# A change to a kernel

A Trainium2 kernel in raw Bass. Each change is traced through the code before it is run; then its result is given, and at the end why.

## The inputs

From the reference program:

~~~python
kernel_name = 'mk_gps_d1_gnn_r8_5b1157'
~~~

The reference program's inputs, by name, type and shape:

~~~text
x: float32 [1250, 768]
src: int32 [40000]
dst: int32 [40000]
edge_type_3: int32 [40000]
L0_gnn_W1: float32 [3, 768, 768]
L0_gnn_q1: float32 [768, 4]
L0_gnn_k1: float32 [768, 4]
L0_gnn_b1: float32 [768]
L0_gnn_W2: float32 [3, 768, 768]
L0_gnn_q2: float32 [768, 1]
L0_gnn_k2: float32 [768, 1]
L0_gnn_b2: float32 [768]
L0_mix_W_qkv: float32 [768, 2304]
L0_mix_b_qkv: float32 [2304]
L0_mix_W_out: float32 [768, 768]
L0_mix_b_out: float32 [768]
L0_ffn_weight_t: int8 [768, 768]
L0_ffn_bias: float32 [768]
~~~

## The kernel

This version passes the check below. Parts that the changes do not touch are left out, as marked.

~~~python
from contextlib import ExitStack
import concourse.bass as bass
from concourse import mybir
F32 = mybir.dt.float32
F16 = mybir.dt.float16
BF16 = mybir.dt.bfloat16
I32 = mybir.dt.int32
I8 = mybir.dt.int8
U16 = mybir.dt.uint16
ALU = mybir.AluOpType
ACT = mybir.ActivationFunctionType
AX = mybir.AxisListType
ds = bass.ds
P = 128
N = 1250
D = 768
E = 40000
# ... lines 18 to 20 left out
K6 = D // P
NB = -(-N // P)
# ... lines 23 to 27 left out
ND = NW * WD
# ... lines 29 to 31 left out
ET = 125
NT = E // ET
NP = NT // 2
# ... lines 35 to 45 left out
WN = 21
NWN = ND // WN
KN = WN * R
QN = NB * KN
QH = QN // 2
NTAB = 64
GN = GW // WN
NG = ND // GW
M2_0 = 1
KEEP = 9856
WT_TILES = 2 * R * K6
PW = 25
OHS = 8
A_STEP = 4096
MAGIC = 12582912.0
def build(nc, x, src, dst, et, W1, q1, k1, b1, W2, q2, k2, b2, Wqkv, bqkv, Wo, bo, wf, bf, W1t, W2t, out):
    ctx = ExitStack()
    with ctx:
        def sem(name):
            return ctx.enter_context(nc.semaphore(name))
        base = 16512
        used = [base]
        def keep(name, shape, dt, size):
            n = size
            for s in shape[1:]:
                n *= s
            t = nc.alloc_sbuf_tensor_at(name, shape, dt, offset=used[0])
            used[0] += -(-n // 32) * 32
            return t
        def place(name, shape, dt, offset):
            return nc.alloc_sbuf_tensor_at(name, shape, dt, offset=base + KEEP + -(-offset // 32) * 32)
# ... lines 77 to 79 left out
        pat = keep("pat", [P, QN], U16, 2)
        iota_l = keep("iota_l", [P, P], F16, 2)
        neg_w = keep("neg_w", [P, NWN], F32, 4)
# ... lines 83 to 85 left out
        stat = keep("stat", [P, 2, 2, 6], F32, 4)
        mv = keep("mv", [P, 2, 2], F32, 4)
        rstd = keep("rstd", [P, 2, 1], F32, 4)
        bq_col = keep("bq_col", [P, K6], F32, 4)
        cst = keep("cst", [P, 4], F32, 4)
        vare = keep("vare", [P, 2, 1], F32, 4)
        fmv = keep("fmv", [P, NDB, 2], F32, 4)
# ... lines 93 to 99 stand in the diff
        wqk2_hi = keep("wqk2_hi", [P, K6, 2 * R], F16, 2)
        wqk2_lo = keep("wqk2_lo", [P, K6, 2 * R], F16, 2)
        codeT = keep("codeT", [P, NT], F32, 4)
        sloT = keep("sloT", [P, NT], F32, 4)
        assert used[0] <= base + KEEP, used
        xt_hi = place("xt_hi", [P, K6, NPAD], F16, 0)
        xt_lo = place("xt_lo", [P, K6, NPAD], F16, 15360)
# ... lines 107 to 130 left out
        bsum = place("bsum", [P, D], F32, 182272)
        b2_bc0 = place("b2_bc0", [P, D], F32, 173056)
        oh_q = place("oh_q", [P, OHS, QN], F16, 190720)
        oh_p = place("oh_p", [P, OHS, P], F16, 200800)
        cb = [place(f"cb{j}", [P, QN], U16, 185344 + 1280 * j) for j in range(2)]
        cc_ = [place(f"cc{j}", [P, QN], U16, 145408 + 1280 * j) for j in range(2)]
        ev = [place(f"ev{j}", [P, CW], F32, 67584 + 1536 * j) for j in range(2)]
        ev2 = [place(f"ev2_{j}", [P, 2, CW], F16, 67584 + 1536 * j) for j in range(2)]
        hn = [place(f"hn{j}", [P, NDB, CW], F32, 72288 + 15360 * j) for j in range(2)]
        kq2 = place("kq2", [2 * R, NPAD], F32, 82944)
        CT = place("CT", [P, NWN, NB, R, WN], U16, 127008)
        assert 127008 + NWN * QN * 2 <= 202900
# ... lines 143 to 149 left out
        e_key = place("e_key", [P, 3, ET], F32, 107328)
        tmm = place("tmm", [P, 3, 2], F32, 108832)
        tbc = place("tbc", [P, 3, 2, NTAB], F32, 108864)
        srow = place("srow", [NTAB, 2, NT], F32, 110400)
        wlo = place("wlo", [NTAB, 2], F32, 112960)
        tix = place("tix", [NTAB, 2, NT], F32, 112992)
# ... lines 156 to 162 stand in the diff
        e_lo = place("e_lo", [P, 3, ET], F32, 121440)
# ... lines 164 to 211 left out
        def scratch(name, shape, dt):
            return nc.dram_tensor(name, shape, dt, kind="Internal").ap()
        acc_d = scratch("acc_d", (NPAD, D), F32)
        xr_d = scratch("xr_d", (H, R, NB, P, HD), F32)
        x2_d = scratch("x2_d", (R, NB, P, 2 * D), F16)
        kq_d = scratch("kq_d", (2 * R * H, NPAD), F32)
# ... lines 218 to 224 stand in the diff
        y_d = scratch("y_d", (ND, D), F32)
        def sub(t, i):
            v = t[:, ds(i, 1)]
# ... lines 228 to 231 left out
        consts_done = sem("consts_done")
# ... lines 233 to 245 left out
        g_done = sem("g_done")
# ... lines 247 to 282 left out
        e_row = sem("e_row")
        e_base = sem("e_base")
        tab_st = sem("tab_st")
        tab_in = sem("tab_in")
        kbc_in = sem("kbc_in")
# ... lines 288 to 293 stand in the diff
        ct_out = [sem(f"ct_out{j}") for j in range(2)]
# ... lines 295 to 350 left out
        def weights_free(eng, c):
            if c < C_Q:
                eng.wait_ge(g_done, NB * (c + 1))
            elif c < C_O:
                eng.wait_ge(q_done, 3 * NRG * (c - C_Q + 1))
            else:
                eng.wait_ge(g_done, NB * (c - 1))
        CH = chunks()
        def w1_segments():
            out, p = [], 0
            while p < NW // 2:
# ... lines 362 to 365 left out
                    q += 1
# ... lines 367 to 380 stand in the diff
        def load_windows(sp, w0, w1, which):
# ... lines 382 to 401 left out
        def store_h(sp, h, parts=(0, 1)):
# ... lines 403 to 430 left out
        def _(sp):
            for a, arr in enumerate((src, dst, et)):
                rows = arr.rearrange("(t e) -> t e", e=ET)
                sp.dma_start(e_int[:, 0:2, a, :], rows[0:2 * P, :].rearrange("(c p) e -> p c e", p=P)).then_inc(e_in, 16)
                sp.dma_start(e_int[0:NT - 2 * P, 2, a, :], rows[2 * P:NT, :]).then_inc(e_in, 16)
            sp.wait_ge(consts_done, 1)
# ... lines 437 to 446 left out
                sp.dma_start(wst[c % 2][:, :, :], CH[c]).then_inc(w_in[c % 2], 16)
# ... lines 448 to 454 stand in the diff
            chunk_load(3)
            for c in range(2):
                if c == 1:
                    chunk_load(4)
                with sp.Fori(0, NB // 2) as ii:
                    store_window(sp, W_K + c * (NB // 2) + ii, cb, 0)
            for c in range(2):
                chunk_load(5 + c)
                with sp.Fori(0, NB // 2) as ii:
# ... lines 464 to 469 stand in the diff
            sp.dma_start(qkn2[:, :, 0:1], q2.rearrange("(k p) h -> p k h", p=P), allow_slow_non_contiguous=True).then_inc(qkn_in, 16)
# ... lines 471 to 475 left out
                sp.dma_start(wt[t % 3][:, :], w[t // K6 % R, t % K6 * P:(t % K6 + 1) * P, :]).then_inc(wt_in[t % 3], 16)
# ... lines 477 to 494 stand in the diff
            sp.dma_start(kq_d[:, :], kq[:, :]).then_inc(kq_st, 16)
            for m in range(2):
# ... lines 497 to 504 stand in the diff
                with sp.Fori(0, NB // 2) as ii:
                    for j in range(2):
                        i = 2 * ii + j
                        sp.wait_ge(g_free, 4 * NB + c * NB + i + 3)
                        sp.dma_start(acc_d[ds(i * P, P), c * CW:(c + 1) * CW], sub(X, i)[:, c * CW:(c + 1) * CW]).then_inc(acc_out, 16)
# ... lines 510 to 519 left out
            for p0, p1, chunk in w1_segments():
                with sp.Fori(p0, p1) as wi:
                    for jw in range(2):
                        w = 2 * wi + jw
                        sp.wait_ge(mb_done, w + 3)
                        sp.dma_start(mb_d[ds(w, 1), :, :].rearrange("o p n -> (o p) n"), mb[jw][0:WK, :]).then_inc(mb_out[jw], 16)
# ... lines 526 to 638 left out
        def _(pool):
            pool.memset(X[:, NB - 1, :], 0.0).then_inc(consts_done, 1)
# ... lines 641 to 646 left out
            pool.memset(V[:, :, :, P:P + 1].rearrange("p b k o -> p (b k) o"), 1.0).then_inc(consts_done, 1)
            pool.wait_ge(consts_done, 2)
            pool.affine_select(out=ident[:, :], in_=ident[:, :], compare_op=ALU.not_equal, fill=1.0, base=0,
                               pattern=[[-1, P]], channel_multiplier=1).then_inc(consts_done, 1)
            pool.wait_ge(consts_done, 3)
            pool.tensor_copy(ident16[:, :], ident[:, :]).then_inc(consts_done, 1)
# ... lines 653 to 655 left out
            pool.affine_select(out=ltri[:, :], in_=ones[0:NTAB, 0:NTAB], compare_op=ALU.is_gt, fill=0.0, base=0,
                               pattern=[[1, NTAB]], channel_multiplier=-1).then_inc(e_const, 1)
# ... lines 658 to 661 left out
            pool.tensor_copy(identb[:, :], ident[:, :]).then_inc(consts_done, 1)
            def w_lo_part(c):
                pool.wait_ge(w_hi_done, c + 1)
                if c >= 2:
                    weights_free(pool, c - 2)
                pool.tensor_tensor(w_lo[c % 2][:, :, :], wst[c % 2][:, :, :], w_hi[c % 2][:, :, :], ALU.subtract).then_inc(w_lo_done, 1)
            def rstd_part(j, n, mean_var, out, rows=P):
                pool.wait_ge(mv_done, n + 1)
                pool.tensor_tensor(vare[0:rows, j, :], mean_var[0:rows, 1:2], cst[0:rows, 0:1], ALU.add).then_inc(vare_done, 1)
                pool.wait_ge(vare_done, n + 1)
                pool.tensor_tensor(out[0:rows, :], vare[0:rows, j, :], cst[0:rows, 1:2], ALU.pow).then_inc(rstd_done, 1)
            with pool.Fori(0, NB // 2) as ii:
                for j in range(2):
# ... lines 675 to 689 stand in the diff
            for n in range(K6 * NRG):
                g, p6 = n // K6, n % K6
                pool.wait_ge(y_hi, n + 1)
                pool.tensor_tensor(yt_lo[:, p6, g * RG:(g + 1) * RG], yv[n % 2][:, :], yt_hi[:, p6, g * RG:(g + 1) * RG],
                                   ALU.subtract).then_inc(y_lo, 1)
            w_lo_part(C_X)
# ... lines 696 to 698 left out
            pool.wait_ge(g_done, 12 * NB)
# ... lines 700 to 713 left out
            pool.wait_ge(g_done, 18 * NB)
            for r in range(1, R):
                pool.memset(x2[r][:, :, 2 * D:2 * D + 1], 1.0).then_inc(one_done, 1)
            for g in range(NG):
                for r in range(R):
                    with pool.Fori(0, NB // 2) as ss:
                        for j in range(2):
# ... lines 721 to 723 left out
                            pool.tensor_tensor(pl2[j][:, 0:GW], p2[j][:, :], ph2[j][:, 0:GW], ALU.subtract).then_inc(plo_done, 1)
# ... lines 725 to 730 left out
            for b in range(NDB):
                pool.wait_ge(f_step, 3 * b + 1)
                pool.tensor_tensor(fx[0:DB, b, :], fx[0:DB, b, :], bf_bc[0:DB, :], ALU.add).then_inc(fb_done, 1)
        @block.scalar
        def _(act):
# ... lines 736 to 742 left out
            with act.Fori(0, NB // 2) as ii:
                for j in range(2):
                    for hf in range(2):
                        n = 2 * (2 * ii + j) + hf
                        act.wait_ge(tr_done, n + 1)
                        act.activation(xt_hi[:, 3 * hf:3 * hf + 3, ds((2 * ii + j) * P, P)],
                                       ps[:, 2 * j + hf, 0:3 * P].rearrange("p (k n) -> p k n", k=3), ACT.Copy).then_inc(th_done, 1)
            act.sem_inc(ct_ev, 1)
            act.sem_inc(ct_out[0], 16)
            act.sem_inc(ct_out[1], 16)
            def window_out(w, bank, stage, u, stored):
# ... lines 754 to 759 stand in the diff
                        n = c * NB + 2 * ii + j
                        act.wait_ge(g_free, n + 3)
                        act.wait_ge(kv_out, n + 1)
                        act.activation(ev_m[j][:, :], ev_t[j][:, :], ACT.Relu, scale=-1.0).then_inc(kv_m, 1)
                        act.wait_ge(kv_m, n + 1)
                        act.activation(ev_m[j][:, :], ev_m[j][:, :], ACT.Exp, scale=-1.0).then_inc(kv_e, 1)
# ... lines 766 to 781 stand in the diff
                        act.wait_ge(q_out, n + 1)
# ... lines 783 to 799 stand in the diff
                if n >= 2:
                    act.wait_ge(y_v, n - 1)
# ... lines 802 to 807 stand in the diff
            act.activation(wqk2_hi[:, :, :], ps[:, 5, 0:K6 * 2 * R].rearrange("p (k n) -> p k n", k=K6), ACT.Copy).then_inc(wqk_step, 1)
# ... lines 809 to 812 left out
            act.activation(kcol_leak[:, :, :], kcol[:, :, :], ACT.Copy, scale=0.2).then_inc(kl_done, 1)
            act.sem_inc(ev_out[0], 16)
            act.sem_inc(ev_out[1], 16)
            act.sem_inc(mb_out[0], 16)
            act.sem_inc(mb_out[1], 16)
            act.sem_inc(mb_done, 2)
            act.sem_inc(mt_tr, 2)
# ... lines 820 to 824 left out
            def xr_part(n, k, j):
                act.wait_ge(ev_out[j], 16 * k + 16)
                act.wait_ge(g_done, 6 * NB + n + 1)
                act.activation(ev[j][:, :], ps[:, 6 + j, 0:CW], ACT.Copy).then_inc(g_free, 1)
            def mask(w, jw):
                act.wait_ge(mt_tr, w + 1)
                act.activation(mt[jw][:, :, :].rearrange("p a (u k) -> p u a k", u=2),
                               CT[:, ds(2 * w, 2), :, :, :].rearrange("p u a r d -> p u a (r d)"),
                               ACT.Relu, bias=cst[:, 3:4], scale=BIG).then_inc(mt_done, 1)
# ... lines 834 to 966 left out
        def _(dve):
# ... lines 968 to 986 left out
            dve.wait_ge(consts_done, 2)
# ... lines 988 to 1008 left out
            dve.wait_ge(consts_done, 5)
            dve.tensor_copy(pat[:, :], patf[:, :]).then_inc(pat_done, 1)
# ... lines 1011 to 1014 left out
            dve.tensor_copy(srow[:, 1, :], ps[0:NTAB, 7, 0:NT]).then_inc(e_row, 1)
            dve.wait_ge(e_const, 1)
            dve.wait_ge(e_row, 1)
            dve.tensor_scalar(wrk[:, :], srow[:, 0, :], wlo[:, 1:2], None, ALU.is_le).then_inc(e_row, 1)
            dve.wait_ge(e_row, 2)
            dve.scalar_tensor_tensor(ovl[:, :], srow[:, 1, :], wlo[:, 0:1], wrk[:, :], ALU.is_ge, ALU.mult).then_inc(e_row, 1)
            dve.wait_ge(e_row, 3)
            dve.scalar_tensor_tensor(srow[:, 0, :], ovl[:, :], -1000.0, tix[:, 1, :], ALU.mult, ALU.add)
            dve.tensor_tensor(srow[:, 1, :], ovl[:, :], tix[:, 0, :], ALU.mult).then_inc(e_row, 1)
            dve.wait_ge(e_row, 4)
            dve.tensor_reduce(tab[:, 3:4], srow[:, 0, :], AX.X, ALU.min)
            dve.tensor_reduce(tab[:, 4:5], srow[:, 1, :], AX.X, ALU.max).then_inc(e_row, 1)
            dve.wait_ge(e_row, 5)
            dve.tensor_scalar(tab[:, 0:1], tab[:, 3:4], float(NP - 3), None, ALU.min).then_inc(e_base, 1)
            dve.wait_ge(e_base, 1)
            dve.tensor_tensor(tab[:, 5:6], tab[:, 4:5], tab[:, 0:1], ALU.subtract).then_inc(e_base, 1)
            dve.wait_ge(e_base, 2)
            dve.tensor_scalar(tab[:, 1:2], tab[:, 5:6], 3.0, None, ALU.max).then_inc(e_row, 1)
            dve.wait_ge(e_tr, 2)
# ... lines 1034 to 1040 stand in the diff
                    dve.bn_stats(stat[0:rows, j, hf, :], src[0:rows, hf * CW:(hf + 1) * CW]).then_inc(st_done, 1)
                dve.wait_ge(st_done, 2 * n + 2)
                dve.memset(tick[:, j:j + 1], 0.0)
                dve.bn_aggr(mean_var[0:rows, :], stat[0:rows, j, :, :].rearrange("p a b -> p (a b)")).then_inc(mv_done, 1)
            def lo_half(i, j, hf):
                dve.wait_ge(th_done, 2 * i + hf + 1)
                dve.tensor_tensor(xt_lo[:, 3 * hf:3 * hf + 3, ds(i * P, P)],
                                  ps[:, 2 * j + hf, 0:3 * P].rearrange("p (k n) -> p k n", k=3),
                                  xt_hi[:, 3 * hf:3 * hf + 3, ds(i * P, P)], ALU.subtract).then_inc(tl_done, 1)
            with dve.Fori(0, NB // 2) as ii:
                for j in range(2):
                    row_stats(sub(X, 2 * ii + j), j, 2 * ii + j, mv[:, j, :])
                for j in range(2):
# ... lines 1054 to 1056 left out
                    dve.tensor_scalar(xn[j][:, :], sub(X, i), mv[:, j, 0:1], rstd[:, j, :], ALU.subtract, ALU.mult).then_inc(ln_done, 1)
# ... lines 1058 to 1060 left out
            dve.sem_inc(oh_free, OHS // 2 - 1)
            def one_hots(w, tile0, count, first):
                with dve.Fori(0, count) as jj:
                    slot = (first + jj) % (OHS // 2) * 2
# ... lines 1065 to 1074 stand in the diff
            dve.wait_ge(bias_in, 64)
            dve.wait_ge(tab_in, 16)
            dve.wait_ge(pat_done, 1)
            count_part(0)
            for c in range(2):
                with dve.Fori(0, NB // 2) as ii:
                    for j in range(2):
                        n = c * NB + 2 * ii + j
                        dve.wait_ge(g_done, n + 1)
                        dve.wait_ge(kv_out, n + 1)
                        dve.tensor_tensor(ev_t[j][:, :], ps[:, 6 + j, 0:CW], bk_bc[:, c * CW:(c + 1) * CW], ALU.add).then_inc(g_free, 1)
                        if j == 0:
                            count_part(W_K + c * (NB // 2) + ii + 1)
                    for j in range(2):
                        n = c * NB + 2 * ii + j
                        dve.wait_ge(kv_e, n + 1)
                        dve.scalar_tensor_tensor(sub(KF, 2 * ii + j)[:, c * CW:(c + 1) * CW], ev_t[j][:, :], 0.0, ev_m[j][:, :],
                                                 ALU.max, ALU.add).then_inc(kv_out, 1)
            for c in range(2):
                with dve.Fori(0, NB // 2) as ii:
                    for j in range(2):
                        i = 2 * ii + j
                        n = (2 + c) * NB + i
                        dve.wait_ge(g_done, n + 1)
# ... lines 1099 to 1104 stand in the diff
            dve.tensor_copy(spread[:, :, :].rearrange("p k (u n) -> p (k u) n", u=2),
                            ident[0:2 * K6, 0:2 * K6].unsqueeze(2).to_broadcast([2 * K6, 2 * K6, P // 2])).then_inc(kvd_done, 1)
            dve.wait_ge(kvd_done, 1)
            for p6 in range(K6):
                o = p6 % 3 * (P + 1)
                for hf in range(2):
                    h0, h1 = 64 * hf, 64 * hf + 64
# ... lines 1112 to 1123 stand in the diff
                        dve.wait_ge(q_out, n + 1)
                        dve.tensor_scalar(q_t[g % 2][:, :], ps[:, g, 0:RG], sub(bq_col, 3 * c + fb), None, ALU.add).then_inc(q_free, 1)
                        if g % 2:
                            for g2 in (g - 1, g):
                                n2 = (3 * c + fb) * NRG + g2
# ... lines 1129 to 1135 stand in the diff
            def invert(g):
                dve.wait_ge(r_step, g + 1)
                dve.reciprocal(rden[:, g * RG:(g + 1) * RG], rden[:, g * RG:(g + 1) * RG]).then_inc(r_step, 1)
            for g in range(NRG):
# ... lines 1140 to 1143 left out
                if g == 0:
                    count_part(W_A)
                for p6 in range(K6):
                    n = K6 * g + p6
# ... lines 1148 to 1155 stand in the diff
            dve.tensor_tensor(wqk2_lo[:, :, :], ps[:, 5, 0:K6 * 2 * R].rearrange("p (k n) -> p k n", k=K6), wqk2_hi[:, :, :],
                              ALU.subtract).then_inc(wqk_step, 1)
            dve.wait_ge(kc_done, 1)
            dve.tensor_copy(kcol[:, :, :], ps[:, 4, 0:NB * 2 * R * H].rearrange("p (i n) -> p i n", i=NB)[:, :, R * H:2 * R * H]).then_inc(kc_free, 1)
            for c in range(2):
                with dve.Fori(0, NB // 2) as ii:
                    for j in range(2):
                        i = 2 * ii + j
                        dve.wait_ge(g_done, 4 * NB + c * NB + i + 1)
                        dve.tensor_tensor(sub(X, i)[:, c * CW:(c + 1) * CW], ps[:, 6 + j, 0:CW], sub(X, i)[:, c * CW:(c + 1) * CW],
                                          ALU.add).then_inc(g_free, 1)
            dve.sem_inc(mk_step, 10)
            dve.wait_ge(kbc_in, 96)
            def maxima(w, jw):
                dve.wait_ge(mb_done, w + 3)
                dve.wait_ge(mk_step, 5 * w + 10)
                for h in range(H):
# ... lines 1173 to 1176 left out
                    dve.tensor_tensor_reduce(out=tt_junk[h % 2][0:WK, :], in0=kbc[0:WK, h, :], in1=mb[jw][0:WK, :], scale=1.0, scalar=2 * BIG,
                                             op0=ALU.subtract, op1=ALU.max, accum_out=mk4[jw][0:WK, h:h + 1]).then_inc(mk_step, 1)
            def keep_maxima(w, jw):
                dve.wait_ge(mk_step, 5 * w + 14)
                dve.tensor_copy(mkt[0:WK, :, ds(w, 1)].rearrange("p h o -> p (h o)"), mk4[jw][0:WK, :]).then_inc(mk_step, 1)
# ... lines 1182 to 1185 left out
            def softmax_tables(t0, nh, tr_count, q_sem, q_count, mr, qr, al, al2, mx, mx2, tq):
# ... lines 1187 to 1191 left out
                for r in range(R):
                    dve.tensor_tensor(al[0:NW, r, :, :].rearrange("p h (u d) -> p h u d", u=2),
                                      mr[0:NW, :, :].rearrange("p h (u r d) -> p h u r d", u=2, r=R)[:, :, :, r, :],
                                      qv[:, r, :, :].rearrange("p h (u d) -> p h u d", u=2), ALU.add).then_inc(t_step, 1)
                dve.wait_ge(t_step, t0 + 4)
                flat = al[0:NW, :, :, :].rearrange("p a b c -> p (a b c)")
                dve.scalar_tensor_tensor(al2[0:NW, :, :, :].rearrange("p a b c -> p (a b c)"), flat, 0.2, flat, ALU.mult, ALU.max).then_inc(t_step, 1)
# ... lines 1199 to 1203 left out
                dve.scalar_tensor_tensor(mx[0:NW, :, :], mx2[0:NW, :, :], 1e-2 * BIG, mx2[0:NW, :, :], ALU.is_gt, ALU.mult).then_inc(t_step, 1)
# ... lines 1205 to 1287 left out
            def group_out(g):
                dve.wait_ge(mm_done, H * R * NB + (g + 1) * R * NB + 2)
                for b in range(2):
                    k = 8 * g + 4 * b
                    bank = 4 * (g % 2) + 2 * b
# ... lines 1293 to 1353 left out
            def block_out(b):
                dve.wait_ge(fb_done, b + 1)
                dve.wait_ge(f_mm, b + 1)
                for hf in range(2):
                    cols = slice(hf * CW, (hf + 1) * CW)
                    dve.scalar_tensor_tensor(fx[0:DB, b, cols], ps[0:DB, 4 + 2 * (b % 2) + hf, 0:CW], 0.02 * 0.01, fx[0:DB, b, cols],
                                             ALU.mult, ALU.add).then_inc(f_out, 1)
# ... lines 1361 to 1365 left out
        def _(pe):
            pe.wait_ge(consts_done, 4)
# ... lines 1368 to 1376 left out
            pe.wait_ge(e_row, 6)
            pe.wait_ge(e_const, 1)
            pe.matmul(ps[0:NTAB, 4, 0:1], ltri[:, :], tab[:, 1:2], start=True, stop=True).then_inc(e_tr, 1)
# ... lines 1380 to 1388 left out
            def product(c, t_hi, t_lo, i, bank):
                hi, lo = w_hi[c % 2], w_lo[c % 2]
                for k in range(K6):
                    a_hi, a_lo = t_hi[:, k, ds(i * P, P)], t_lo[:, k, ds(i * P, P)]
                    pe.matmul(ps[:, bank, 0:CW], a_hi, hi[:, k, :], start=(k == 0), stop=False)
                    pe.matmul(ps[:, bank, 0:CW], a_hi, lo[:, k, :], start=False, stop=False)
# ... lines 1395 to 1403 stand in the diff
                            mm = pe.matmul(ps[:, bank + q, 0:QH], oh_p[0:ET, ds(slot, 1), :].rearrange("p o n -> p (o n)"),
                                             oh_q[0:ET, ds(slot, 1), q * QH:(q + 1) * QH].rearrange("p o n -> p (o n)"),
                                             start=start and u == 0, stop=stop and u == 1, skip_group_check=True)
# ... lines 1407 to 1413 stand in the diff
                tile(count - 1, False, True).then_inc(ct_cnt, 1)
            pe.wait_ge(tab_in, 16)
            for c in range(4):
                pe.wait_ge(w_lo_done, c + 1)
                with pe.Fori(0, NB // 2) as ii:
                    for j in range(2):
                        n = c * NB + 2 * ii + j
# ... lines 1421 to 1431 stand in the diff
                o = p6 % 3 * (P + 1)
                for b in range(NB):
                    rows = P if b < NB - 1 else TAIL
                    last = pe.matmul(ps[:, 4 + p6 // 3, o:o + P + 1], KF[0:rows, b, p6 * P:(p6 + 1) * P], V[0:rows, b, p6, :],
# ... lines 1436 to 1441 stand in the diff
                for k in range(K6):
# ... lines 1443 to 1451 left out
            pe.wait_ge(ct_ev, W_Q + 1)
            for c in range(2):
# ... lines 1454 to 1464 stand in the diff
                                n = (3 * c + fb) * NRG + g
# ... lines 1466 to 1471 left out
                    if c == 0 and fb == 0:
                        pe.wait_ge(kvd_done, 2)
# ... lines 1474 to 1484 stand in the diff
                    last = pe.matmul(ps[0:2 * K6, g, 0:RG], zm[:, p6, :], QF[:, p6, g * RG:(g + 1) * RG], start=(p6 == 0), stop=(p6 == K6 - 1))
# ... lines 1486 to 1488 left out
            for n in range(K6 * NRG):
                g, p6 = n // K6, n % K6
                if p6 == 0:
# ... lines 1492 to 1494 left out
                pe.matmul(ps[:, n % 2, 0:RG], kvd[:, p6, :], QF[:, p6, g * RG:(g + 1) * RG], start=True, stop=True)
# ... lines 1496 to 1504 stand in the diff
                    for k in range(K6):
# ... lines 1506 to 1522 left out
            pe.wait_ge(ct_ev, NWN + 1)
            for c in range(2):
                cc = C_O + c
                pe.wait_ge(w_lo_done, cc + 1)
                with pe.Fori(0, NB // 2) as ii:
                    for j in range(2):
                        pe.wait_ge(g_free, 4 * NB + c * NB + 2 * ii + j + 1)
                        product(cc, yt_hi, yt_lo, 2 * ii + j, 6 + j).then_inc(g_done, 1)
# ... lines 1531 to 1541 left out
            for p0, p1, chunk in w1_segments():
# ... lines 1543 to 1545 left out
                with pe.Fori(p0, p1) as wi:
                    for jw in range(2):
                        w = 2 * wi + jw
                        after = p1 < NW // 2 or jw == 0
                        if chunk[jw] is not None:
                            for j in range(2):
                                pe.wait_ge(g_free, 6 * NB + 2 * w + j + 1)
                                product(C_X + chunk[jw], xt_hi, xt_lo, 2 * w + j - NB * chunk[jw], 6 + j).then_inc(g_done, 1)
# ... lines 1554 to 1613 left out
            def unit_products2(g, r, s, j, first):
# ... lines 1615 to 1617 left out
                for b in range(2):
                    bank = 4 * (g % 2) + 2 * b
# ... lines 1620 to 1691 left out
~~~

## The check

Each version is built for the chip and then run in the instruction-level simulator with its race detector on. The run must end, and the outputs must be finite and agree with the reference within bounds. A version can fail by a data race, a semaphore race, a deadlock, NaN or inf, wrong values, a read of memory that it has not written, or a refusal by the build. The simulator fills memory that was never written with NaN and refuses most reads of bytes that still belong to an earlier tile.

## Change 1, to the kernel above

~~~diff
--- before.py
+++ after.py
@@ -93,7 +93,7 @@
         frstd = keep("frstd", [P, NDB, 1], F32, 4)
         tick = keep("tick", [P, 2], F32, 4)
         ones = keep("ones", [P, P], F32, 4)
-        tabrow = keep("tabrow", [1, 4 * NTAB], I32, 4)
+        tabrow = keep("tabrow", [1, NTAB], I32, 4)
         zm = keep("zm", [P, K6, 2 * K6], F32, 4)
         wqk_hi = keep("wqk_hi", [P, K6, 2 * R * H], F16, 2)
         wqk_lo = keep("wqk_lo", [P, K6, 2 * R * H], F16, 2)
@@ -156,7 +156,7 @@
         ovl = place("ovl", [NTAB, NT], F32, 115552)
         wrk = place("wrk", [NTAB, NT], F32, 116832)
         tab = place("tab", [NTAB, 8], F32, 118112)
-        tabi = place("tabi", [NTAB, 4], I32, 118144)
+        tabi = place("tabi", [NTAB, 1], I32, 118144)
         ltri = place("ltri", [NTAB, NTAB], F32, 118176)
         e_blk = place("e_blk", [P, 3, ET], F32, 118432)
         e_code = place("e_code", [P, 3, ET], F32, 119936)
@@ -218,7 +218,7 @@
         kq2_d = scratch("kq2_d", (2 * R, NPAD), F32)
         mb_d = scratch("mb_d", (NW, WK, ND), BF16)
         ct_d = scratch("ct_d", (P, NWN, QN), U16)
-        tab_d = scratch("tab_d", (1, 4 * NTAB), I32)
+        tab_d = scratch("tab_d", (1, NTAB), I32)
         tq_d = scratch("tq_d", (2, R * H, ND), F32)
         tq2_d = scratch("tq2_d", (2, R, ND), F32)
         h_d = scratch("h_d", (ND, D), F32)
@@ -288,6 +288,8 @@
         blk_done = sem("blk_done")
         pat_done = sem("pat_done")
         oh_rdy = sem("oh_rdy")
+        lo_abs = sem("lo_abs")
+        lo_rdy = sem("lo_rdy")
         oh_free = sem("oh_free")
         ct_cnt = sem("ct_cnt")
         ct_ev = sem("ct_ev")
@@ -367,14 +369,15 @@
                 out.append((p, q, (chunk(2 * p), chunk(2 * p + 1))))
                 p = q
             return out
-        def window(eng, w, with_tile0=True):
-            tile0 = eng.value_load(tabrow[0:1, ds(4 * w, 1)], min_val=0, max_val=NP - 3) if with_tile0 else None
-            count = eng.value_load(tabrow[0:1, ds(4 * w + 1, 1)], min_val=3, max_val=NP)
-            first = eng.value_load(tabrow[0:1, ds(4 * w + 2, 1)], min_val=0, max_val=NWN * NP)
+        def window(eng, w):
+            word = eng.value_load(tabrow[0:1, ds(w, 1)], min_val=0, max_val=(NWN * NP << 16) + (NP << 8) + NP)
+            tile0 = eng.snap(word & 255, min_val=0, max_val=NP - 3)
+            count = eng.snap((word >> 8) & 255, min_val=3, max_val=NP)
+            first = eng.snap(word >> 16, min_val=0, max_val=NWN * NP)
             return tile0, count, first
-        W_K, W_V, W_Q, W_A = 0, 2 * (NB // 2), 6 * (NB // 2), 6 * (NB // 2) + 2 * K6 + 1
-        def att_window(n):
-            return W_A + n - n // 4 if n % 4 != 3 and W_A + n - n // 4 < NWN else None
+        W_K, W_V, W_S, W_Q, W_R, W_A = 0, NB, 3 * NB, 3 * NB + 2, 3 * NB + 2 + 3 * K6, 3 * NB + 3 + 3 * K6
+        ATT_STEPS = (0, 3, 5, 8, 11, 13, 16, 19, 21)
+        assert W_A + len(ATT_STEPS) == NWN
         def store_window(sp, w, stage, u):
             sp.wait_ge(ct_ev, w + 2)
             sp.dma_start(ct_d[:, ds(w, 1), :].rearrange("p o n -> p (o n)"), stage[u][:, :]).then_inc(ct_out[u], 16)
@@ -448,7 +451,7 @@
             chunk_load(0)
             chunk_load(1)
             sp.wait_ge(e_row, 7)
-            sp.dma_start(tab_d.rearrange("o (w c) -> (o w) c", c=4), tabi[:, :]).then_inc(tab_st, 16)
+            sp.dma_start(tab_d.rearrange("o w -> w o"), tabi[:, :]).then_inc(tab_st, 16)
             sp.wait_ge(tab_st, 16)
             sp.dma_start(tabrow[:, :], tab_d[:, :]).then_inc(tab_in, 16)
             chunk_load(2)
@@ -464,6 +467,8 @@
                     for u in range(2):
                         store_window(sp, W_V + 2 * (c * (NB // 2) + ii) + u, cb, u)
             chunk_load(7)
+            for u in range(2):
+                store_window(sp, W_S + u, cb, u)
             sp.wait_ge(kvs_done, 2)
             sp.dma_start(qkn[:, :, 0, :], q1.rearrange("(k p) h -> p k h", p=P), allow_slow_non_contiguous=True).then_inc(qkn_in, 16)
             sp.dma_start(qkn[:, :, 1, :], k1.rearrange("(k p) h -> p k h", p=P), allow_slow_non_contiguous=True).then_inc(qkn_in, 16)
@@ -477,18 +482,19 @@
             for t in range(3):
                 wq_load(t)
             for q in range(K6):
-                store_window(sp, W_Q + 2 * q, cc_, 0)
+                store_window(sp, W_Q + 3 * q, cc_, 0)
+                store_window(sp, W_Q + 3 * q + 1, cc_, 1)
                 for t in range(3 * q + 3, 3 * q + 6):
                     wq_load(t)
-                store_window(sp, W_Q + 2 * q + 1, cc_, 1)
+                store_window(sp, W_Q + 3 * q + 2, cc_, 0)
             for t in range(WT_TILES // 2 + 3, WT_TILES // 2 + 6):
                 wq_load(t)
-            store_window(sp, W_A - 1, cc_, 0)
+            store_window(sp, W_R, cc_, 0)
             for t in range(WT_TILES // 2 + 6, WT_TILES // 2 + 9):
                 wq_load(t)
             for n in range(K6 * NRG):
-                if att_window(n) is not None:
-                    store_window(sp, att_window(n), cc_, (att_window(n) - W_A) % 2)
+                if n in ATT_STEPS:
+                    store_window(sp, W_A + ATT_STEPS.index(n), cc_, (1 + ATT_STEPS.index(n)) % 2)
                 if n % 2 and WT_TILES // 2 + 9 + n // 2 < WT_TILES:
                     wq_load(WT_TILES // 2 + 9 + n // 2)
             sp.wait_ge(kr_out, NRG)
@@ -497,8 +503,8 @@
                 weights_load(sp, m)
             sp.wait_ge(kq_st, 16)
             sp.wait_ge(y_lo, K6 * NRG + 2)
-            sp.wait_ge(ct_out[0], 16 * 36 + 16)
-            sp.wait_ge(ct_out[1], 16 * 24 + 16)
+            sp.wait_ge(ct_out[0], 16 * 38 + 16)
+            sp.wait_ge(ct_out[1], 16 * 22 + 16)
             for w0 in range(2, NWN, 10):
                 load_windows(sp, w0, min(w0 + 10, NWN), 1)
             for c in range(2):
@@ -675,15 +681,16 @@
                     rstd_part(j, 2 * ii + j, mv[:, j, :], rstd[:, j, :])
             w_lo_part(0)
             w_lo_part(1)
+            w_lo_part(2)
+            w_lo_part(3)
+            w_lo_part(4)
             pool.wait_ge(bias_in, 64)
+            pool.wait_ge(g_done, 4 * NB)
             pool.tensor_tensor(bsum[:, :], bsum[:, :], b2_bc0[:, :], ALU.add).then_inc(xb_done, 1)
             pool.wait_ge(xb_done, 1)
             pool.wait_ge(ln_done, NB)
             with pool.Fori(0, NB) as i:
                 pool.tensor_tensor(sub(X, i), sub(X, i), bsum[:, :], ALU.add).then_inc(xb_done, 1)
-            w_lo_part(2)
-            w_lo_part(3)
-            w_lo_part(4)
             w_lo_part(5)
             w_lo_part(6)
             w_lo_part(7)
@@ -754,6 +761,25 @@
                 act.wait_ge(ct_cnt, w + 1)
                 act.wait_ge(ct_out[u], 16 * stored + 16)
                 act.activation(stage[u][:, :].rearrange("p (q n) -> p q n", q=2), ps[:, bank:bank + 2, 0:QH], ACT.Copy).then_inc(ct_ev, 1)
+            def low_hots(w):
+                tile0, count, first = window(act, w)
+                with act.Fori(0, count) as jj:
+                    slot = (first + jj) % (OHS // 2) * 2
+                    t = nc.s_assert_within(2 * (tile0 + jj), 0, NT - 2, skip_runtime_bounds_check_because="tile0 + count <= NP for every window of the table")
+                    act.wait_ge(oh_free, first + jj + 1)
+                    act.wait_ge(tab_in, 16)
+                    for u in range(2):
+                        last = act.activation(oh_p[0:ET, ds(slot + u, 1), :].rearrange("p o n -> p (o n)"), iota_l[0:ET, :], ACT.Abs,
+                                              bias=sloT[0:ET, ds(t + u, 1)], scale=-1.0)
+                    last.then_inc(lo_abs, 1)
+                    act.wait_ge(lo_abs, first + jj + 1)
+                    act.wait_ge(e_row, 7)
+                    act.activation(oh_p[0:ET, ds(slot, 2), :].rearrange("p o n -> p (o n)"), oh_p[0:ET, ds(slot, 2), :].rearrange("p o n -> p (o n)"),
+                                   ACT.Relu, bias=ones[0:ET, 0:1], scale=-1.0).then_inc(lo_rdy, 1)
+            act.wait_ge(tab_in, 16)
+            act.wait_ge(e_row, 7)
+            act.wait_ge(consts_done, 5)
+            low_hots(0)
             for c in range(2):
                 with act.Fori(0, NB // 2) as ii:
                     for j in range(2):
@@ -766,16 +792,25 @@
                         if j == 0:
                             w = W_K + c * (NB // 2) + ii
                             window_out(w, 0, cb, 0, w)
+                            low_hots(w + 1)
                 w_hi_part(c + 2)
             for c in range(2):
                 with act.Fori(0, NB // 2) as ii:
                     m = c * (NB // 2) + ii
                     for u in range(2):
-                        window_out(W_V + 2 * m + u, 2 * u, cb, u, m + (W_V if u == 0 else 0))
+                        low_hots(W_V + 2 * m + u + 1)
+                        window_out(W_V + 2 * m + u, 2 - 2 * u, cb, u, m + (W_V if u == 0 else 0))
                 w_hi_part(c + 4)
+            for u in range(2):
+                low_hots(W_S + u + 1)
+                window_out(W_S + u, 2 - 2 * u, cb, u, 10 + (W_V if u == 0 else 0))
             for c in range(2):
                 with act.Fori(0, 3) as fb:
-                    window_out(W_Q + 2 * (3 * c + fb), 6, cc_, 0, 20 + 3 * c + fb)
+                    q = 3 * c + fb
+                    window_out(W_Q + 3 * q, 6, cc_, 0, 21 + 2 * q)
+                    low_hots(W_Q + 3 * q + 1)
+                    window_out(W_Q + 3 * q + 1, 6, cc_, 1, 11 + q)
+                    low_hots(W_Q + 3 * q + 2)
                     for g in range(NRG):
                         n = (3 * c + fb) * NRG + g
                         act.wait_ge(q_free, n + 5)
@@ -783,17 +818,19 @@
                         act.activation(q_m[g % 2][:, :], q_t[g % 2][:, :], ACT.Relu, scale=-1.0).then_inc(q_mm, 1)
                         act.wait_ge(q_mm, n + 1)
                         act.activation(q_m[g % 2][:, :], q_m[g % 2][:, :], ACT.Exp, scale=-1.0).then_inc(q_ee, 1)
-                    window_out(W_Q + 2 * (3 * c + fb) + 1, 6, cc_, 1, 10 + 3 * c + fb)
+                    window_out(W_Q + 3 * q + 2, 6, cc_, 0, 22 + 2 * q)
+                    low_hots(W_Q + 3 * q + 3)
                 w_hi_part(C_O + c)
             def y_hi_part(n):
                 g, p6 = n // K6, n % K6
                 act.wait_ge(y_v, n + 1)
                 act.activation(yt_hi[:, p6, g * RG:(g + 1) * RG], yv[n % 2][:, :], ACT.Copy).then_inc(y_hi, 1)
-            window_out(W_A - 1, 6, cc_, 0, 26)
+            window_out(W_R, 6, cc_, 0, 33)
+            low_hots(W_A)
             def att_out(n):
-                if n >= 0 and att_window(n) is not None:
-                    k = att_window(n) - W_A
-                    window_out(W_A + k, 6, cc_, k % 2, k // 2 + (16 if k % 2 else 27))
+                if n in ATT_STEPS:
+                    k = ATT_STEPS.index(n)
+                    window_out(W_A + k, 6, cc_, (1 + k) % 2, k // 2 + (34 if k % 2 else 17))
             for n in range(K6 * NRG):
                 att_out(n - 1)
                 act.wait_ge(y_done, n + 1)
@@ -802,6 +839,8 @@
                 act.activation(rbc[n % 2][:, :], ps[:, 2 + n % 2, 0:RG], ACT.Copy).then_inc(rbc_done, 1)
                 if n >= 1:
                     y_hi_part(n - 1)
+                    if n - 1 in ATT_STEPS and n - 1 != ATT_STEPS[-1]:
+                        low_hots(W_A + ATT_STEPS.index(n - 1) + 1)
             y_hi_part(K6 * NRG - 1)
             act.wait_ge(wt_used, WT_TILES)
             act.activation(wqk_hi[:, :, :], ps[:, 4, 0:K6 * 2 * R * H].rearrange("p (k n) -> p k n", k=K6), ACT.Copy).then_inc(wqk_step, 1)
@@ -1034,7 +1073,10 @@
             dve.tensor_copy(tab[:, 2:3], ps[0:NTAB, 4, 0:1]).then_inc(e_base, 1)
             dve.wait_ge(e_base, 3)
             dve.wait_ge(e_row, 6)
-            dve.tensor_copy(tabi[:, :], tab[:, 0:4]).then_inc(e_row, 1)
+            dve.scalar_tensor_tensor(tab[:, 6:7], tab[:, 1:2], 256.0, tab[:, 0:1], ALU.mult, ALU.add)
+            dve.tensor_copy(tab[:, 7:8], tab[:, 2:3]).then_inc(e_base, 1)
+            dve.wait_ge(e_base, 4)
+            dve.tensor_copy(tabi[:, :].bitcast(U16), tab[:, 6:8]).then_inc(e_row, 1)
             dve.wait_ge(x_in, 32)
             def row_stats(src, j, n, mean_var, rows=P):
                 for hf in range(2):
@@ -1065,10 +1107,8 @@
                     t = nc.s_assert_within(2 * (tile0 + jj), 0, NT - 2, skip_runtime_bounds_check_because="tile0 + count <= NP for every window of the table")
                     dve.wait_ge(oh_free, first + jj + 1)
                     for u in range(2):
-                        dve.tensor_scalar(oh_q[0:ET, ds(slot + u, 1), :].rearrange("p o n -> p (o n)"), pat[0:ET, :],
-                                          codeT[0:ET, ds(t + u, 1)], neg_w[0:ET, ds(w, 1)], ALU.subtract, ALU.is_equal)
-                        last = dve.tensor_scalar(oh_p[0:ET, ds(slot + u, 1), :].rearrange("p o n -> p (o n)"), iota_l[0:ET, :],
-                                                 sloT[0:ET, ds(t + u, 1)], None, ALU.is_equal)
+                        last = dve.tensor_scalar(oh_q[0:ET, ds(slot + u, 1), :].rearrange("p o n -> p (o n)"), pat[0:ET, :],
+                                                 codeT[0:ET, ds(t + u, 1)], neg_w[0:ET, ds(w, 1)], ALU.subtract, ALU.is_equal)
                     last.then_inc(oh_rdy, 1)
             def count_part(w):
                 one_hots(w, *window(dve, w))
@@ -1099,6 +1139,7 @@
                         dve.tensor_tensor(sub(V, i)[:, 3 * c:3 * c + 3, 0:P], ps[:, 6 + j, 0:CW].rearrange("p (k n) -> p k n", k=3),
                                           bk_bc[:, D + c * CW:D + (c + 1) * CW].rearrange("p (k n) -> p k n", k=3), ALU.add).then_inc(g_free, 1)
                         count_part(W_V + 2 * (c * (NB // 2) + ii) + j + 1)
+            count_part(W_S + 1)
             dve.wait_ge(kvs_done, 2)
             dve.memset(kvd[:, :, :], 0.0)
             dve.memset(zm[:, :, :], 0.0)
@@ -1112,12 +1153,14 @@
                     dve.tensor_copy(kvd[h0:h1, p6, h0:h1], ps[h0:h1, 4 + p6 // 3, o + h0:o + h1])
                     last = dve.tensor_copy(zm[h0:h1, p6, 2 * p6 + hf:2 * p6 + hf + 1], ps[h0:h1, 4 + p6 // 3, o + P:o + P + 1])
             last.then_inc(kvd_done, 1)
+            count_part(W_Q)
             dve.wait_ge(xb_done, NB + 1)
-            dve.wait_ge(ct_out[0], 16 * 20 + 16)
-            dve.wait_ge(ct_out[1], 16 * 10 + 16)
+            dve.wait_ge(ct_out[0], 16 * 21 + 16)
+            dve.wait_ge(ct_out[1], 16 * 11 + 16)
             for c in range(2):
                 with dve.Fori(0, 3) as fb:
-                    count_part(W_Q + 2 * (3 * c + fb) + 1)
+                    count_part(W_Q + 3 * (3 * c + fb) + 1)
+                    count_part(W_Q + 3 * (3 * c + fb) + 2)
                     for g in range(NRG):
                         n = (3 * c + fb) * NRG + g
                         dve.wait_ge(q_done, n + 1)
@@ -1129,7 +1172,7 @@
                                 dve.wait_ge(q_ee, n2 + 1)
                                 dve.scalar_tensor_tensor(sub(QF, 3 * c + fb)[:, g2 * RG:(g2 + 1) * RG], q_t[g2 % 2][:, :], 0.0, q_m[g2 % 2][:, :],
                                                          ALU.max, ALU.add).then_inc(q_out, 1)
-                    count_part(W_Q + 2 * (3 * c + fb) + 2)
+                    count_part(W_Q + 3 * (3 * c + fb) + 3)
             for g in range(NRG):
                 dve.wait_ge(r_mm, g + 1)
                 dve.tensor_scalar(rden[:, g * RG:(g + 1) * RG], ps[0:2 * K6, g, 0:RG], 1e-6, None, ALU.max).then_inc(r_step, 1)
@@ -1148,8 +1191,8 @@
                     dve.wait_ge(rbc_done, n + 1)
                     dve.wait_ge(y_lo, n + 1)
                     dve.tensor_tensor(yv[n % 2][:, :], ps[:, n % 2, 0:RG], rbc[n % 2][:, :], ALU.mult).then_inc(y_v, 1)
-                    if att_window(n) is not None and att_window(n) + 1 < NWN:
-                        count_part(att_window(n) + 1)
+                    if n in ATT_STEPS and n != ATT_STEPS[-1]:
+                        count_part(W_A + ATT_STEPS.index(n) + 1)
             dve.wait_ge(wqk_step, 2)
             dve.tensor_tensor(wqk_lo[:, :, :], ps[:, 4, 0:K6 * 2 * R * H].rearrange("p (k n) -> p k n", k=K6), wqk_hi[:, :, :],
                               ALU.subtract).then_inc(wqk_step, 1)
@@ -1395,9 +1438,11 @@
                     last = pe.matmul(ps[:, bank, 0:CW], a_lo, hi[:, k, :], start=False, stop=(k == K6 - 1))
                 return last
             pe.wait_ge(tl_done, 2 * NB + 4)
-            def count_window(w, bank, count, first):
+            def count_window(w, bank, out_first, table):
+                _, count, first = table
                 def tile(jj, start, stop):
                     pe.wait_ge(oh_rdy, first + jj + 1)
+                    pe.wait_ge(lo_rdy, first + jj + 1)
                     for u in range(2):
                         slot = (first + jj) % (OHS // 2) * 2 + u
                         for q in range(2):
@@ -1407,7 +1452,7 @@
                         if u == 0:
                             mm.then_inc(oh_free, 1)
                     return mm
-                pe.wait_ge(ct_ev, w + 1)
+                pe.wait_ge(ct_ev, w + 1 - out_first)
                 tile(0, True, False)
                 with pe.Fori(1, count - 1) as jj:
                     tile(jj, False, False)
@@ -1421,11 +1466,11 @@
                         w = W_K + c * (NB // 2) + ii if c < 2 else W_V + 2 * ((c - 2) * (NB // 2) + ii) + j
                         counted = c >= 2 or j == 0
                         if counted:
-                            _, count, first = window(pe, w, False)
+                            table = window(pe, w)
                         pe.wait_ge(g_free, n + 1)
                         product(c, xt_hi, xt_lo, 2 * ii + j, 6 + j).then_inc(g_done, 1)
                         if counted:
-                            count_window(w, 0 if c < 2 else 2 * j, count, first)
+                            count_window(w, 0 if c < 2 else 2 - 2 * j, c >= 2, table)
             pe.wait_ge(kv_out, 2 * NB + 2)
             pe.wait_ge(g_free, 4 * NB + 2)
             for p6 in range(K6):
@@ -1436,6 +1481,7 @@
                                      start=(b == 0), stop=(b == NB - 1))
                 if p6 % 3 == 2:
                     last.then_inc(kvs_done, 1)
+                    count_window(W_S + p6 // 3, 2 - 2 * (p6 // 3), 1, window(pe, W_S + p6 // 3))
             def wq_tile(t):
                 r, nb = t // K6 % R, t % K6
                 pe.wait_ge(wt_in[t % 3], 16 * (t // 3 + 1))
@@ -1454,11 +1500,12 @@
                 cc = C_Q + c
                 pe.wait_ge(w_lo_done, cc + 1)
                 for fb in range(3):
-                    wa = W_Q + 2 * (3 * c + fb)
-                    of_wa, of_wb = window(pe, wa, False)[1:], window(pe, wa + 1, False)[1:]
+                    wa = W_Q + 3 * (3 * c + fb)
                     for k in range(K6):
-                        if k == K6 // 2:
-                            count_window(wa, 6, *of_wa)
+                        if k in (2, 4):
+                            count_window(wa + k // 2 - 1, 6, 0, table)
+                        if k in (0, 2, 4):
+                            table = window(pe, wa + k // 2)
                         w_h, w_l = w_hi[cc % 2][:, k, fb * P:(fb + 1) * P], w_lo[cc % 2][:, k, fb * P:(fb + 1) * P]
                         for step, (w, t) in enumerate(((w_h, xt_hi), (w_h, xt_lo), (w_l, xt_hi))):
                             for g in range(NRG):
@@ -1474,11 +1521,11 @@
                         pe.wait_ge(qkn_in, 64)
                     for t in range(3 * (3 * c + fb), 3 * (3 * c + fb) + 3):
                         wq_tile(t)
-                    count_window(wa + 1, 6, *of_wb)
-            of_w = window(pe, W_A - 1, False)[1:]
+                    count_window(wa + 2, 6, 0, table)
+            table = window(pe, W_R)
             for t in range(WT_TILES // 2, WT_TILES // 2 + 3):
                 wq_tile(t)
-            count_window(W_A - 1, 6, *of_w)
+            count_window(W_R, 6, 0, table)
             pe.wait_ge(q_out, 2 * 3 * NRG + 2)
             for g in range(NRG):
                 for p6 in range(K6):
@@ -1496,9 +1543,9 @@
                 pe.matmul(ps[:, 2 + n % 2, 0:RG], spread[:, p6, :], rden[:, g * RG:(g + 1) * RG], start=True, stop=True).then_inc(y_done, 1)
                 if n % 2 and WT_TILES // 2 + 6 + n // 2 < WT_TILES:
                     wq_tile(WT_TILES // 2 + 6 + n // 2)
-                if att_window(n) is not None:
-                    wa = att_window(n)
-                    count_window(wa, 6, *window(pe, wa, False)[1:])
+                if n in ATT_STEPS:
+                    wa = W_A + ATT_STEPS.index(n)
+                    count_window(wa, 6, 0, window(pe, wa))
             def node_columns(hi, lo, n):
                 for i in range(NB):
                     o = ps[:, 4, i * n:(i + 1) * n]
~~~

### Trace

1. The hunks in order:
   - `tabrow`, `tabi` and `tab_d` shrink to one I32 word per window.
   - Semaphores `lo_abs` and `lo_rdy` are new.
   - `window` unpacks one word. The offsets become W_K=0, W_V=10, W_S=30, W_Q=32, W_R=50, W_A=51, with nine ATT windows.
   - SP stores are renumbered, and the totals become 38 and 22.
   - Pool moves `w_lo_part(2..4)` ahead of the `bsum` add and adds a `g_done` wait.
   - ACT gains `low_hots`, which builds `oh_p`, and calls it around `window_out`.
   - DVE packs the word, builds only `oh_q`, and gains `count_part(W_S+1)` and others.
   - PE waits on `lo_rdy`, gets `out_first`, swaps banks 0 and 2, and counts W_S between the KV products.

2. Is the packed word right? Column 6 = count*256 + tile0, at most 160*256+157 = 41117, which fits U16. Column 7 = first, at most 9600. `tabi[:, :].bitcast(U16)` has two halves per partition, low half first, matching `word & 255`, `>> 8` and `>> 16`. The largest word is near 9600*65536 = 629 million, below 2^31. `e_base` reaches 4 on the second of two ordered DVE instructions, and the reader waits for 4. `e_row` still ends at 7. Columns 6 and 7 lie inside the eight of `tab`. The word closes. The DMA into `tab_d.rearrange("o w -> w o")` moves 64 single elements; the Trainium skill gives no rule that refuses it.

3. Are the new ACT operands legal and equal in value? `Abs(-iota + slo)`, then `Relu(1 - that)`, gives 1 on equality and 0 elsewhere, since the values are integers. `lo_abs` separates the Abs activations from the in-place Relu. `iota_l` and `sloT` have writers in omitted lines; ACT waits `tab_in` 16, `e_row` 7 and `consts_done` 5. Nothing printed contradicts those waits.

4. Do the staging counts agree?
   - Stage 0: 10 K windows, 10 V windows (stored = m+10), W_S at 20, Q at 21+2q and 22+2q, W_R at 33, odd ATT k from 34. The last total is 38.
   - Stage 1: V gives m, W_S+1 is 10, Q is 11+q, even ATT k from 17. The total is 22.
   - Both match SP's final waits, and DVE's 21 and 11 match the counts before Q. This closes.

5. Is ring reuse safe? `oh_free` starts at 3, and PE adds one at u=0 of each tile. Global tile t waits for t+1, so t-2 tiles have passed u=0 and tile t-4 has fully finished. The skill's TensorE page says matmuls complete in program order. There are four slot pairs, so no overwrite follows. The same arithmetic bounds how far ahead ACT may run: with all earlier windows consumed, `oh_free` = first+3, so jj = 0, 1, 2 pass. jj = 3 waits for first+4, which needs PE to start the same window.

6. Does that lead deadlock in K? ACT does `window_out(w)`, then `low_hots(w+1)`. PE's count of w+1 waits `ct_ev` w+2, which out(w) has supplied. Products 2w+1 and 2w+2 need evacuations 2w-1 and 2w, both before DVE's `count_part(w+1)`. K closes.

7. And in V, where ACT calls `low_hots(w+1)` before `window_out(w)`? PE waits only `ct_ev >= w` there. Window 11 needs 11, reached by out(9). Window 12 needs 12, reached by out(10), issued before `low_hots(12)`. Bank pairs alternate 2,3 and 0,1, so the relaxed wait still protects each bank. For weights, chunk 3 needs `w_hi_part(3)` after K, and Pool's moved `w_lo_part(3)` no longer sits behind `bsum`. V closes.

8. W_S, u=0: ACT issues `low_hots(31)`, then out(30). PE counts 31 after `ct_ev >= 31`, which is out(29), already earlier on ACT. `kvs_done` is incremented before that count, and DVE has queued `count_part(31)`. This closes.

9. W_S, u=1: ACT issues `low_hots(32)`, then `window_out(31, ...)`. Who consumes window 32? PE does, in the Q loop at k=2. Before that loop stands the unchanged `pe.wait_ge(ct_ev, W_Q + 1)`, now a wait for 33. `ct_ev` begins at 1 from `act.sem_inc(ct_ev, 1)` and gains one per output, so outputs 0..30 bring it to 32. Value 33 needs out(31).

10. That output stands behind `low_hots(32)` on ACT. If window 32's count is 3, its three passes clear, out(31) follows and PE continues. With count 4 or more, the pass jj=3 waits `oh_free >= first+4`. PE can raise it only by starting window 32, and PE is held at `ct_ev >= 33`. The cycle is ACT to PE to ACT. DVE's `count_part(32)` halts at the same semaphore and cannot help. Does PE issue another window in between? After count 31 come only `wq_tile`'s definition, omitted lines and this wait; no printed line opens the cycle.

11. What is the count? `window` allows 3 to NP=160. A window holds 21 nodes at about 32 edges each, 672 edges, while a tile pair holds 250. Even for sorted edges that is 2.7 pairs, spanning three or four depending on alignment. Window 32 begins near edge 21504, pair 86.02, and ends near 88.7, so three pairs are possible, but a small random shift gives four. Unsorted edges give far more. The input order is not printed, so the count stays data-dependent.

12. The remaining places: in Q, out(32) precedes `low_hots(33)`, out(33) precedes `low_hots(34)`, and out(34) precedes `low_hots(35)`. W_R and ATT also output first. `oh_p` reads are held by `lo_rdy`. These close.

13. The leading fault is the order at W_S+1: ACT fills window 32 before emptying window 31, while PE demands the emptying first. It binds whenever window 32 spans more than three pairs, which is the likelier case. The forecast is a hang; a pass rests on that count being exactly three.

Verdict before the run: it deadlocks (chance of passing: 30 in 100).

### Result

The version deadlocked.

~~~text
DeadlockException: Deadlock detected!
simulate(): machine quiescent with 5 timeline(s) still parked — deadlock:
  Core 0: ACT waits for PE, PE waits for ACT.
  The program has branches, so an instruction said to be still to come may never run.
  Core 0: ACT is stuck at I-2944 (EventSemaphore): oh_free (Sem165) is 121 and must be >= 122. PE I-13445 (Matmult, kernel.py:1449) would add 1, but comes 34 instructions after I-13377, where PE is stuck; 83 more instructions would add to it.
  Core 0: PE is stuck at I-13377 (EventSemaphore, just before kernel.py:373): ct_ev (Sem167) is 32 and must be >= 33. ACT I-2992 (Activation, kernel.py:763) would add 1, but comes 14 instructions after I-2944, where ACT is stuck; 16 more instructions would add to it.
  Core 0: PL is stuck at I-1634 (EventSemaphore, just before kernel.py:673): w_hi_done (Sem113) is 6 and must be >= 7. ACT I-3290 (Activation, kernel.py:747) would add 1, but comes 105 instructions after I-2944, where ACT is stuck; 13 more instructions would add to it.
  Core 0: SP is stuck at I-364 (DMACopy, kernel.py:383): ct_ev (Sem167) is 32 and must be >= 33. ACT I-2992 (Activation, kernel.py:763) would add 1, but comes 14 instructions after I-2944, where ACT is stuck; 16 more instructions would add to it.
  Core 0: DVE is stuck at I-26148 (FusedRegOps, just before kernel.py:1110): oh_free (Sem165) is 121 and must be >= 122. PE I-13445 (Matmult, kernel.py:1449) would add 1, but comes 34 instructions after I-13377, where PE is stuck; 83 more instructions would add to it.
~~~

## Trying a fix

Steps 9 and 10 found it: I-2944 is `low_hots(W_Q)` waiting for `oh_free` 122 against 121, so window 32 starts at pair 118; PE needs `ct_ev` 33. Banks 0 and 1 need that wait, so ACT must reorder. Likely the same slip: DVE's attention `count_part` precedes `y_v` for step 3.

~~~diff
--- before.py
+++ after.py
@@ -803,6 +803,6 @@
                 w_hi_part(c + 4)
             for u in range(2):
+                window_out(W_S + u, 2 - 2 * u, cb, u, 10 + (W_V if u == 0 else 0))
                 low_hots(W_S + u + 1)
-                window_out(W_S + u, 2 - 2 * u, cb, u, 10 + (W_V if u == 0 else 0))
             for c in range(2):
                 with act.Fori(0, 3) as fb:
@@ -1192,6 +1192,6 @@
                     dve.wait_ge(y_lo, n + 1)
                     dve.tensor_tensor(yv[n % 2][:, :], ps[:, n % 2, 0:RG], rbc[n % 2][:, :], ALU.mult).then_inc(y_v, 1)
-                    if n in ATT_STEPS and n != ATT_STEPS[-1]:
-                        count_part(W_A + ATT_STEPS.index(n) + 1)
+                    if n - 1 in ATT_STEPS and n - 1 != ATT_STEPS[-1]:
+                        count_part(W_A + ATT_STEPS.index(n - 1) + 1)
             dve.wait_ge(wqk_step, 2)
             dve.tensor_tensor(wqk_lo[:, :, :], ps[:, 4, 0:K6 * 2 * R * H].rearrange("p (k n) -> p k n", k=K6), wqk_hi[:, :, :],
~~~

Output 31 needs only count 31, whose low one-hots are already issued, so `ct_ev` reaches 33 before `low_hots(32)` can block. In attention, DVE now releases `y_v` for step s+1 before filling the next window, as a gap of three steps likely requires of PE. The left-out `y_v` wait and `invert` calls are the main risk, with later faults that the first hang hid. Buffer sizes and totals do not change. Chance of passing: 79 in 100.

The patched version passed the check.

The run confirms that emptying first at both spare windows ends the hang; the patched version was not run on a chip. The reorder cures the fault. It gives up filling window 31 ahead of output 30, which was not at fault: by the trace, swapping only the second spare window would end this hang. The DVE hunk rests on PE's left-out `y_v` wait, and no run tested it alone. The `y_v` at stake for step 3 is that of step 1: PE's step 3 overwrites `ps[:, n % 2, 0:RG]`, which DVE reads for `y_v` of step 1, so PE must be held until then. Whether DVE would have blocked before it depends on the pair counts of those windows, which are not printed.

## Why change 1 failed

The rule is semaphore arithmetic in the code: an in-order engine must not enter a wait that only its consumer can end while the consumer waits for that engine's later output. The message confirms it.

Before the change DVE built `oh_p`, so ACT emptied windows without waiting on `oh_free`. The same PE wait was harmless.

In-order engines on a chip would face the same waits, so a chip would hang too (not run).

The trace in hindsight. Steps 9 and 10 decided it, and both hold.

Step 10 crossed left-out lines between the KV products and the PE wait. The stuck PE instruction shows nothing there released the ring. Step 11 only guessed the count: the stop on the fourth pass settles that window 32 has at least four pairs. The 118 is `first`, the running count of pairs over the windows, not the pair of edges near 86 in step 11, so windows 0 to 31 average about 3.7 pairs.

Step 12 closed the attention windows because outputs come first on ACT. That does not follow. After step 0, DVE's `count_part(W_A + 1)` came before `y_v` of step 1, and PE needs that `y_v` before step 3 may reuse the bank and window W_A + 1 may start. With four or more pairs in that window this would be a second cycle. The count is not printed, and the runs leave open whether it occurs.

To carry over. When one engine gains the filling of a ring beside the emptying it already did, check at each phase boundary whether the consumer's relaxed wait still applies, and count whether the fill fits in the free slots before the emptying that the consumer awaits.
